# A change to a kernel

A Trainium2 kernel in raw Bass. Each change is traced through the code before it is run; then its result is given, and at the end why.

## The inputs

The reference program's inputs, by name, type and shape:

~~~text
L0_attn_x: float32 [16, 512, 128]
L0_attn_M_init: float32 [128, 128]
L0_attn_eta_w: float32 [128]
L0_attn_eta_b: float32 [1]
L0_attn_alpha_w: float32 [128]
L0_attn_alpha_b: float32 [1]
L0_attn_gate_w: float32 [128]
L0_attn_gate_b: float32 [1]
L0_attn_vg_w1: float32 [128, 128]
L0_attn_vg_w2: float32 [128, 128]
L0_ffn_Wq: float32 [128, 128]
L0_ffn_bq: float32 [128]
L0_ffn_Wk: float32 [128, 128]
L0_ffn_bk: float32 [128]
L0_ffn_Wv: float32 [128, 128]
L0_ffn_bv: float32 [128]
L0_ffn_Wo: float32 [128, 128]
L0_ffn_bo: float32 [128]
L0_ffn_router_w: float32 [128, 1]
L0_ffn_router_b: float32 [1]
L0_ffn_W1: float32 [4, 128, 512]
L0_ffn_b1: float32 [4, 512]
L0_ffn_W2: float32 [4, 512, 128]
L0_ffn_b2: float32 [4, 128]
L0_ffn_ln1_g: float32 [128]
L0_ffn_ln1_b: float32 [128]
L0_ffn_ln2_g: float32 [128]
L0_ffn_ln2_b: float32 [128]
~~~

## The kernel

This version passes the check below. Parts that the changes do not touch are left out, as marked.

~~~python
from collections import namedtuple
from contextlib import ExitStack
import concourse.bass as bass
from concourse import mybir
F32 = mybir.dt.float32
BF16 = mybir.dt.bfloat16
I32 = mybir.dt.int32
ACT = mybir.ActivationFunctionType
ALU = mybir.AluOpType
AX = mybir.AxisListType
P = 128
EPS = 1e-5
N_HEAD = 16
SPLIT = 3
SHIFTS = 2
# ... lines 16 to 25 left out
def memory_program(nc, io, x_tok, vg_t, ident, ones, steady, later_loads, later_constants):
    B, S, D = io.x.shape
    TILES = B * S // P
    CH = 64
    NCH = S // CH
    HALVES = P // CH
    TPB = S // P
    CW = CH + 1
    G = 2
    GB = B // G
    QUARTERS = 4
    STRIP = 32
    STRIPS = P // STRIP
    TQ = TILES // QUARTERS
    with ExitStack() as ctx:
        def sb(name, shape, dt=F32):
# ... lines 42 to 60 stand in the diff
            vareps = sb2("vareps", [P, TILES])
            rstd = sb2("rstd", [P, TILES])
            neghalf = sb2("neghalf", [P, TILES])
# ... lines 64 to 91 stand in the diff
            rstd_done = sem2("rstd_done")
            xn_done = sem2("xn_done")
            sumsq_step = sem2("sumsq_step")
            kinv_done = sem2("kinv_done")
            key_w_done = sem2("key_w_done")
            t_done = sem2("t_done")
            xhat_done = sem2("xhat_done")
            wt_done = sem2("wt_done")
# ... lines 100 to 117 stand in the diff
            def _(sp):
                for q in range(QUARTERS):
                    sp.dma_start(x_tok[:, quarter(q), :], x_rows[:, quarter(q), :]).then_inc(x_in[q], 16)
                later_loads(sp)
            @block.scalar
            def _(act):
                for n, w in enumerate((io.M_init, io.vg_w1, io.vg_w2)):
                    act.dma_start(raw_w[:, n, :], w).then_inc(w_in, 16)
                for n, (w, b) in enumerate(((io.eta_w, io.eta_b), (io.alpha_w, io.alpha_b), (io.gate_w, io.gate_b))):
# ... lines 127 to 157 stand in the diff
                pool.memset(ident[:], 0.0).then_inc(consts, 1)
# ... lines 159 to 165 stand in the diff
                pool.affine_select(out=halfmask[:, 0:1], in_=halfmask[:, 0:1], compare_op=ALU.is_ge, fill=0.0,
                                   base=CH - 1, pattern=[[0, 1]], channel_multiplier=-1).then_inc(consts, 1)
# ... lines 168 to 177 stand in the diff
                    pool.tensor_tensor(rstd[:, at], vareps[:, at], neghalf[:, at], ALU.pow).then_inc(rstd_done, 1)
                    pool.wait_ge(rstd_done, q + 1)
                    pool.tensor_tensor(sumsq[:, 0, at], meanvar[:, at, 1], rstd[:, at], ALU.mult).then_inc(sumsq_step, 1)
                    pool.wait_ge(sumsq_step, 3 * q + 1)
                    pool.tensor_tensor(sumsq[:, 1, at], sumsq[:, 0, at], rstd[:, at], ALU.mult).then_inc(sumsq_step, 1)
                    pool.wait_ge(sumsq_step, 3 * q + 2)
                    pool.tensor_scalar(sumsq[:, 2, at], sumsq[:, 1, at], float(D), 1e-10, ALU.mult, ALU.max)\
                        .then_inc(sumsq_step, 1)
                    pool.wait_ge(sumsq_step, 3 * q + 3)
# ... lines 187 to 302 stand in the diff
            def sems(name):
                return [c3.enter_context(nc.semaphore(f"{name}{g}")) for g in range(G)]
            y = sb3("y", [P, G, GB, CH])
            hid = sb3("hid", [P, G, GB * CH])
# ... lines 307 to 311 left out
            mta = sb3("mta", [P, B, D])
# ... lines 313 to 317 left out
            scale = sb3("scale", [P, G, GB])
            keep = sb3("keep", [P, G, GB])
            half = sb3("half", [P, GB])
# ... lines 321 to 327 stand in the diff
            err_done, errs_done, diag_done, spread_mm, keep_done, mta_done, ssq_done = (
                sems(n) for n in ("err_done", "errs_done", "diag_done", "spread_mm", "keep_done", "mta_done", "ssq_done"))
            norm_mm, norm_c, norm_done, ninv_a, ninv_b, scale_done = (
                sems(n) for n in ("norm_mm", "norm_c", "norm_done", "ninv_a", "ninv_b", "scale_done"))
            block = c3.enter_context(nc.Block())
            HB = GB // 2
            def y_part(g, lo, hi):
                return ps_y[g][:, :, 0:HB * CW].rearrange("p k (b t) -> p k b t", t=CW)[:, :, :, lo:hi]
            def steps(engine, body):
                body(0, True, False)
                with engine.Fori(1, NCH - 1) as c:
                    body(c, False, False)
                body(NCH - 1, False, True)
            def at(c):
# ... lines 342 to 348 stand in the diff
                def keep_running(n):
                    for _ in range(n):
                        pe.matmul(ps_h[1][:, GB:512], steady[:, 0:P], steady[:, GB:512], start=True, stop=True)
                def sums(g, c):
                    pe.wait_ge(hsum_done[g], c + 1)
                    pe.matmul(ps_h[g][:, 0:GB], w2t[:], hsum[:, g], start=True, stop=True).then_inc(hs_mm[g], 1)
                def body(c, first, last):
                    for g in range(G):
                        if not first:
                            pe.wait_ge(ssq_done[g], c * GB)
                            pe.matmul(ps_h[g][:, 0:GB], ones[:], ssq[:, g, :], start=True, stop=True).then_inc(norm_mm[g], 1)
# ... lines 360 to 366 stand in the diff
                    for g in range(G):
                        pe.wait_ge(y_done[g], c + 1)
                        pe.matmul(ps_h[g][:], w1t[:], y[:, g].rearrange("p b t -> p (b t)"), start=True, stop=True)\
# ... lines 370 to 375 left out
                    else:
                        for g in range(G):
# ... lines 378 to 380 left out
                            for k in range(2):
                                mm = pe.matmul(ps_y[g][:, k, :], ones[:],
                                               diag[:, g, k * HB:(k + 1) * HB, :].rearrange("p b d -> p (b d)"),
                                               start=True, stop=True)
                                mm.then_inc(spread_mm[g], 1)
# ... lines 386 to 390 left out
            def _(act):
                def squared_norms(g, c):
                    act.wait_ge(norm_mm[g], c)
                    act.activation(norm2[:, g], ps_h[g][:, 0:GB], ACT.Copy).then_inc(norm_c[g], 1)
                def body(c, first, last):
                    if not first:
                        for g in range(G):
                            for b in range(GB):
# ... lines 399 to 401 left out
                                if b >= 2:
                                    act.wait_ge(ssq_done[g], c * GB + (b - 1 - GB))
                                act.activation(sq[:, g, b % 2, :], mt[:, g * GB + b, :], ACT.Square,
# ... lines 405 to 413 stand in the diff
                            kept = act.activation(mta[:, b, :], mt[:, b, :], ACT.Copy, scale=factor)
                        kept.then_inc(mta_done[0], 1)
                    for g in range(G):
                        act.wait_ge(h_mm[g], c + 1)
                        if not first:
                            act.wait_ge(v_mm[g], c)
                        act.activation(hid[:, g], ps_h[g][:], ACT.Silu).then_inc(h_done[g], 1)
# ... lines 421 to 427 stand in the diff
                            pool.wait_ge(norm_c[g], c)
# ... lines 429 to 435 stand in the diff
                            factor = keep[:, 1]
# ... lines 437 to 449 stand in the diff
                    dve.tensor_tensor(vg_t[:, g * GB:(g + 1) * GB, bass.ds(c * CH, CH)],
                                      ps_v[g][:].rearrange("p (b t) -> p b t", t=CH), y[:, g], ALU.add)\
                       .then_inc(v_done[g], 1)
                def body(c, first, last):
                    for g in range(G):
                        if not first:
# ... lines 456 to 465 left out
                        if first:
                            dve.tensor_copy(out_y, y_part(g, 0, CH)).then_inc(y_done[g], 1)
                            dve.tensor_copy(out_lead, y_part(g, CH, CW)).then_inc(lead_done[g], 1)
                        else:
# ... lines 470 to 477 left out
                            dve.tensor_tensor(out_lead, y_part(g, CH, CW), s, ALU.mult).then_inc(lead_done[g], 1)
                    def error(g):
# ... lines 480 to 487 left out
                        dve.tensor_tensor(diag[:, g], ident[:].rearrange("p (a d) -> p a d", a=1).broadcast_to([P, GB, D]),
                                          err_s[:, g].rearrange("p (b a) -> p b a", a=1).broadcast_to([P, GB, D]),
                                          ALU.mult).then_inc(diag_done[g], 1)
                    def update(g):
                        dve.wait_ge(mta_done[g], c + 1)
                        if not first:
                            dve.wait_ge(ssq_done[g], c * GB)
                        for b in range(GB):
                            if b % HB == 0:
# ... lines 497 to 503 stand in the diff
                            dve.wait_ge(h_done[g], c + 1)
                            dve.tensor_reduce(hsum[:, g], hid[:, g].rearrange("p (b t) -> p b t", t=CH), AX.X, ALU.add)\
                               .then_inc(hsum_done[g], 1)
# ... lines 507 to 513 left out
def attention_program(nc, io, x_tok, vg_t, ident, ones, steady, rows_dram, SEG, row_w, count, passed_by, loaded, experts_of):
    B, S, D = io.x.shape
# ... lines 516 to 519 left out
    PAIRS = H // 2
    LOADS = 14 + 12 + 2 * io.W1.shape[0]
    QUADS = H // 4
    STACKED = QUADS - 1
# ... lines 524 to 534 left out
    VW = VALUE_W
    RING = 4
    E = io.W1.shape[0]
# ... lines 538 to 554 left out
    def wait(engine, semaphore, value):
        if value.__class__ is not int or value > 0:
            engine.wait_ge(semaphore, value)
            if engine.engine == mybir.EngineType.SP:
                engine.sem_inc(sp_passed, 1)
    def steps(engine, body, last=LAST):
# ... lines 561 to 564 left out
    sp_passed, pool_passed, _ = passed_by
    with ExitStack() as ctx:
        def sb(name, shape, dt=F32):
            return ctx.enter_context(nc.sbuf_tensor("a_" + name, shape, dt))
        def sem(name):
            return ctx.enter_context(nc.semaphore("a_" + name))
        wq, wk, wv, wo, bqk, rows_b, router_b, bv_col, w_in, ks, vaug, set_up = loaded
        bv_rep = sb("bv_rep", [P, P])
        w_room = sb("w_room", [P, S])
        stats = sb("stats", [P, T, 6])
# ... lines 575 to 577 left out
        rstd = sb("rstd", [P, T])
# ... lines 579 to 596 left out
        halves = sb("halves", [P, 4, T])
# ... lines 598 to 616 left out
        ps_o = ctx.enter_context(nc.psum_tensor("ps_o", [P, S], F32))
        ps_m = ctx.enter_context(nc.psum_tensor("ps_m", [P, S], F32))
        consts = sem("consts")
        bv_done = sem("bv_done")
        bias_mm = sem("bias_mm")
        bias_done = sem("bias_done")
        misc_full = sem("misc_full")
        misc_free = sem("misc_free")
        stat_done = sem("stat_done")
# ... lines 626 to 679 left out
        def spread(ap):
            return ap.rearrange("p (t a) -> p t a", a=1).broadcast_to([P, T, D])
# ... lines 682 to 696 left out
        def _(sp):
# ... lines 698 to 767 left out
        def _(pe):
            pe.wait_ge(w_in, 16 * LOADS)
            def keep_running(n):
                for _ in range(n):
                    pe.matmul(ps_s[:, 0, :], steady[:, 0:P], steady[:], start=True, stop=True)
            def bias():
# ... lines 774 to 777 left out
            def misc(i, r, name):
# ... lines 779 to 781 left out
                if name == "vg":
                    for t in tiles:
                        mm = pe.transpose(ps_m[:, t], vg_t[:, i + 2, t], ident[:])
                elif name == "z":
                    wait(pe, z_done, 2 * (i + 3))
                    for n, t in enumerate(tiles):
                        mm = pe.transpose(ps_m[:, t], z[:, n, :], ident[:])
# ... lines 789 to 1266 left out
class Experts:
    def __init__(self, ctx, nc, io, ident, rows_dram, seg, row_w, block_w, count, passed_by, ln_gb, biases_all, out, room,
                 neghalf, banks, scattered, sent):
        B, S, D = io.x.shape
        E, _, F = io.W1.shape
        self.io, self.out, self.ident, self.rows_dram, self.count = io, out, ident, rows_dram, count
# ... lines 1273 to 1275 left out
        self.D, self.E, self.N = D, E, B * S
# ... lines 1277 to 1280 left out
        self.ROWS = ROWS = 4
# ... lines 1282 to 1285 left out
        def sb(name, shape, dt=F32):
            return ctx.enter_context(nc.sbuf_tensor("e_" + name, shape, dt))
# ... lines 1288 to 1294 left out
        at = ROWS * wide
# ... lines 1296 to 1301 left out
        at = PAIR * FT * block_w
# ... lines 1303 to 1319 left out
        self.first = sb("first", [P, LATE])
        self.table = sb("table", [P, 2, self.NB], I32)
        self.work = sb("work", [P, 3, LATE])
        self.biases = [sb(f"biases{r}", [P, 1, FT + 1]) for r in range(RING)]
        self.stats = sb("stats", [P, T, 6])
        self.mv = sb("mv", [P, T, 2])
        self.vareps = sb("vareps", [P, T])
        self.rstd = sb("rstd", [P, T])
        self.ids = [sb(f"ids{r}", [P, T], I32) for r in range(RING)]
        self.ps_f, self.ps_a, self.ps_y, self.ps_b = banks
        self.consts = sem("consts")
# ... lines 1331 to 1343 left out
        self.stat_done = sem("stat_done")
# ... lines 1345 to 1391 left out
    def sp_load(self, sp, j):
        io, E, block_w = self.io, self.E, self.block_w
        at, w, r = slice(j, j + 1), j % self.RING, j % self.ROWS
# ... lines 1395 to 1403 left out
        if j >= self.ROWS:
            sp.wait_ge(self.result_done, j + 1 - self.ROWS)
# ... lines 1406 to 1408 left out
    def sp_pad_behind(self, sp):
        E, seg, block_w, T = self.E, self.seg, self.block_w, self.T
        sp.wait_ge(self.consts, 6)
# ... lines 1412 to 1421 left out
    def pe_turn(self, pe, j):
        r = j % self.ROWS
        pe.wait_ge(self.rows_in[r], 16 * (j // self.ROWS + 1))
        self.wait(pe, self.xt_done, j)
        for t in range(self.T):
            mm = pe.transpose(self.ps_a[:, t * P:(t + 1) * P], self.rows[r][:, t, 0:self.D], self.ident[:])
        mm.then_inc(self.xt_mm, 1)
# ... lines 1429 to 1437 left out
    def pe_layer2(self, pe, j):
        FT = self.FT
        self.wait(pe, self.y_done, j)
        for f in range(FT):
# ... lines 1442 to 1444 left out
            mm = pe.matmul(self.ps_y, self.w2[j % self.RING][:, f, :], self.hid[j % self.PAIR][:, f, :], start=(f == 0), stop=(f == FT - 1))
        mm.then_inc(self.y_mm, 1)
    def pe_back(self, pe, j):
        pe.wait_ge(self.y_done, j + 1)
        self.wait(pe, self.r_done, j)
        for t in range(self.T):
            mm = pe.transpose(self.ps_b[:, t * P:(t + 1) * P], self.y_t[j % self.PAIR][:, t * P:(t + 1) * P], self.ident[:])
        mm.then_inc(self.back_mm, 1)
# ... lines 1453 to 1456 left out
    def act_inputs(self, act, j):
        act.wait_ge(self.xt_mm, j + 1)
        self.wait(act, self.hid_mm, (j - 1) * self.FT)
        act.activation(self.x_t[j % self.PAIR], self.ps_a, ACT.Copy).then_inc(self.xt_done, 1)
# ... lines 1461 to 1470 left out
    def act_end(self, act, j):
# ... lines 1472 to 1475 left out
        act.activation(self.y_t[j % self.PAIR], self.ps_y, ACT.Identity,
                       bias=self.biases[j % self.RING][:, 0, self.FT:self.FT + 1])\
# ... lines 1478 to 1481 left out
    def chain(self, dve, ins):
        ins.then_inc(self.step, 1)
# ... lines 1484 to 1490 left out
    def table_of(self, lo, hi):
        NBL = hi - lo
        return (NBL, self.block_no[:, 0:NBL], self.passed_e[:, 0:NBL, :], self.expert[:, 0:NBL], self.first[:, 0:NBL],
                self.work[:, :, 0:NBL])
    def dve_table_experts(self, dve, lo, hi, ahead):
        NBL, no, passed_e, expert, first, work = self.table_of(lo, hi)
# ... lines 1497 to 1503 left out
    def dve_table_rows(self, dve, lo, hi):
        NBL, no, passed_e, expert, first, work = self.table_of(lo, hi)
# ... lines 1506 to 1511 left out
        dve.tensor_scalar(self.table[:, 0, lo:hi], expert, float(self.E - 1), None, ALU.min).then_inc(self.table_done, 1)
    def dve_early(self, dve):
        E, filled, blocks_i, n, ends, taken = self.E, self.filled, self.blocks_i, self.n_blocks, self.ends, self.taken
        dve.wait_ge(self.consts, 4)
# ... lines 1516 to 1540 left out
    def dve_block(self, dve, j, meanwhile=None):
        T, D = self.T, self.D
        r = j % self.RING
        rows, r_in, stats, mv, tn = self.rows[j % self.ROWS], self.r_in, self.stats, self.mv, self.tn
# ... lines 1545 to 1552 left out
        for t in range(T):
            dve.bn_stats(stats[:, t, :], r_in[:, t, :]).then_inc(self.stat_done, 1)
        dve.wait_ge(self.stat_done, T * (j + 1))
        dve.sem_inc(self.dve_passed, 1)
        for t in range(T):
            dve.bn_aggr(mv[:, t, :], stats[:, t, :]).then_inc(self.mean_done, 1)
# ... lines 1559 to 1564 left out
        for t in range(T):
            dve.tensor_scalar(tn[:, t, :], r_in[:, t, :], mv[:, t, 0:1], self.rstd[:, t:t + 1],
                              ALU.subtract, ALU.mult).then_inc(self.tn_done, 1)
# ... lines 1568 to 1573 left out
def program(nc, io, out):
    B, S, D = io.x.shape
    E = io.W1.shape[0]
    TILES = B * S // P
# ... lines 1578 to 1580 left out
    with ExitStack() as ctx:
        ident = ctx.enter_context(nc.sbuf_tensor("ident", [P, P], F32))
        ones = ctx.enter_context(nc.sbuf_tensor("ones", [P, P], F32))
        count = ctx.enter_context(nc.sbuf_tensor("count", [P, E], F32))
        passed_by = [ctx.enter_context(nc.semaphore(f"{engine}_passed")) for engine in ("sp", "pool", "dve")]
        sent = [ctx.enter_context(nc.semaphore(f"sent{r}")) for r in range(3)]
        rows_dram = nc.dram_tensor("rows", (E * SEG + (E - 1) * BLOCK_W, ROW_W), F32, kind="Internal").ap()
        ln_gb = ctx.enter_context(nc.sbuf_tensor("ln_gb", [P, 2, D], F32))
        FT = io.W1.shape[2] // P
        biases_all = ctx.enter_context(nc.sbuf_tensor("biases_all", [P, E, FT + 1], F32))
        with ExitStack() as tokens:
            x_tok = tokens.enter_context(nc.sbuf_tensor("x_tok", [P, TILES, D], F32))
            vg_t = tokens.enter_context(nc.sbuf_tensor("vg_t", [P, B, S], F32))
            wq, wk, wv, wo = (tokens.enter_context(nc.sbuf_tensor(n, [P, D], F32)) for n in ("wq", "wk", "wv", "wo"))
            bqk, rows_b, router_b, bv_col = (tokens.enter_context(nc.sbuf_tensor(n, shape, F32)) for n, shape in (
                ("bqk", [P, 2]), ("rows_b", [P, 5, D]), ("router_b", [P, 1]), ("bv_col", [P, 1])))
            params_in = tokens.enter_context(nc.semaphore("params_in"))
            heads, tiles, head_w = N_HEAD, S // P, D // N_HEAD
            ks = [tokens.enter_context(nc.sbuf_tensor(f"ks{r}", [P, heads // 2, S], BF16)) for r in range(2)]
            vaug = [tokens.enter_context(nc.sbuf_tensor(f"vaug{r}", [P, tiles, heads, VALUE_W], F32)) for r in range(2)]
            minus = tokens.enter_context(nc.sbuf_tensor("minus", [SHIFTS, S], BF16))
            steady = tokens.enter_context(nc.sbuf_tensor("steady", [P, S], BF16))
            set_up = tokens.enter_context(nc.semaphore("set_up"))
# ... lines 1604 to 1613 stand in the diff
                        pool.memset(vaug[r][:, :, h, one:one + 1], 1.0).then_inc(set_up, 1)
            def later_loads(sp):
                for own, w in ((wq, io.Wq), (wk, io.Wk)):
# ... lines 1617 to 1630 left out
                sp.dma_start(rows_b[:, 4, :], io.router_w.rearrange("d a -> a d").broadcast_to([P, D])).then_inc(params_in, 16)
                sp.dma_start(router_b[:], on_all(io.router_b, 1)).then_inc(params_in, 16)
                sp.dma_start(ln_gb[:, 0, :], on_all(io.ln2_g, D)).then_inc(params_in, 16)
                sp.dma_start(ln_gb[:, 1, :], on_all(io.ln2_b, D)).then_inc(params_in, 16)
                for e in range(E):
# ... lines 1636 to 1642 stand in the diff
                        sp.dma_start(ks[r][first:first + SHIFTS, :, :],
                                     minus[:].rearrange("p (a t) -> p a t", a=1).broadcast_to([SHIFTS, heads // 2, S]))\
                          .then_inc(set_up, 16)
            memory_program(nc, io, x_tok, vg_t, ident, ones, steady, later_loads, later_constants)
            def experts_of(inner, room, neghalf, banks, scattered):
                return Experts(inner, nc, io, ident, rows_dram, SEG, ROW_W, BLOCK_W, count, passed_by, ln_gb, biases_all, out,
                               room, neghalf, banks, scattered, sent)
            attention_program(nc, io, x_tok, vg_t, ident, ones, steady, rows_dram, SEG, ROW_W, count, passed_by,
# ... lines 1651 to 1664 left out
~~~

## The check

Each version is built for the chip and then run in the instruction-level simulator with its race detector on. The run must end, and the outputs must be finite and agree with the reference within bounds. A version can fail by a data race, a semaphore race, a deadlock, NaN or inf, wrong values, a read of memory that it has not written, or a refusal by the build. The simulator fills memory that was never written with NaN and refuses most reads of bytes that still belong to an earlier tile.

## Change 1, to the kernel above

~~~diff
--- before.py
+++ after.py
@@ -42,19 +42,22 @@
             return ctx.enter_context(nc.sbuf_tensor(name, shape, dt))
         def sem(name):
             return ctx.enter_context(nc.semaphore(name))
-        xhat = sb("xhat", [P, B, NCH, CW])
-        key = sb("key", [P, B, NCH])
+        xhat = sb("xhat", [P, B, NCH, CW + 1])
         mt = sb("mt", [P, B, D])
         coef_keep = sb("coef_keep", [P, NCH, B])
         coef_err = sb("coef_err", [P, NCH, B])
         w1t = sb("w1t", [P, D])
         w2t = sb("w2t", [P, D])
-        minit_t = sb("minit_t", [P, D])
         with ExitStack() as c2:
             def sb2(name, shape, dt=F32):
                 return c2.enter_context(nc.sbuf_tensor(name, shape, dt))
             def sem2(name):
                 return c2.enter_context(nc.semaphore(name))
+            TILE_W = HALVES * (CW + 1)
+            ROWS = STRIP // 2
+            GATES = B // STRIPS
+            KINDS = 2 * STRIPS
+            MEANS = KINDS * GATES * NCH
             xn = vg_t[:].rearrange("p b (j d) -> p (b j) d", d=D)
             stats = sb2("stats", [P, TILES, 6])
             meanvar = sb2("meanvar", [P, TILES, 2])
@@ -64,28 +67,30 @@
             sumsq = sb2("sumsq", [P, 3, TILES])
             kinv = sb2("kinv", [P, TILES])
             halfmask = sb2("halfmask", [P, HALVES])
-            key_w = sb2("key_w", [P, TILES, 2, HALVES])
+            turn = sb2("turn", [P, 2, TQ, HALVES, CW + 1])
             vecs = sb2("vecs", [P, 3])
             gate_rep = sb2("gate_rep", [P, P])
-            token_rep = sb2("token_rep", [P, 2, STRIP])
-            strips = sb2("strips", [P, STRIPS])
-            select = sb2("select", [P, STRIPS, P])
+            token_rep = sb2("token_rep", [P, STRIP])
+            strips = sb2("strips", [P, KINDS])
+            kinds = sb2("kinds", [P, 2])
             strip_bias = sb2("strip_bias", [P, 1])
-            sig_sum = sb2("sig_sum", [P, B // 2, NCH])
+            sig_sum = sb2("sig_sum", [P, GATES, NCH])
+            sig_parts = sb2("sig_parts", [P, KINDS, GATES * NCH])
             biases = sb2("biases", [P, 3])
             raw_w = sb2("raw_w", [P, 3, D])
-            sig = sb2("sig", [P, B // 2, S])
+            sig = sb2("sig", [P, GATES, S])
             gate = sb2("gate", [P, B, NCH])
             alpha = sb2("alpha", [P, B, NCH])
             eta = sb2("eta", [P, B, NCH])
-            ps_t = c2.enter_context(nc.psum_tensor("ps_t", [P, 2, S], F32))
+            rest = sb2("rest", [P, B, NCH])
+            ps_t = c2.enter_context(nc.psum_tensor("ps_t", [P, 4, 512], F32))
             ps_g = c2.enter_context(nc.psum_tensor("ps_g", [P, 2, S], F32))
-            ps_k = c2.enter_context(nc.psum_tensor("ps_k", [P, TILES, 2, HALVES], F32))
-            ps_w = c2.enter_context(nc.psum_tensor("ps_w", [P, 4, P], F32))
-            ps_b = c2.enter_context(nc.psum_tensor("ps_means", [P, STRIPS, B // 2, NCH], F32))
+            ps_w = c2.enter_context(nc.psum_tensor("ps_w", [P, 3, P], F32))
+            ps_b = c2.enter_context(nc.psum_tensor("ps_means", [P, 512], F32))
             x_in = [sem2(f"x_in{q}") for q in range(QUARTERS)]
             w_in = sem2("w_in")
             consts = sem2("consts")
+            turn_set = sem2("turn_set")
             stat_done = sem2("stat_done")
             mean_done = sem2("mean_done")
             vareps_done = sem2("vareps_done")
@@ -100,18 +105,17 @@
             wt_copied = sem2("wt_copied")
             rep_done = sem2("rep_done")
             gates_mm = sem2("gates_mm")
-            bias_done = sem2("bias_done")
+            bias_step = sem2("bias_step")
             sum_done = sem2("sum_done")
+            parts_done = sem2("parts_done")
             sig_done = sem2("sig_done")
             means_mm = sem2("means_mm")
-            key_mm = sem2("key_mm")
-            key_done = sem2("key_done")
             gate_mm = sem2("gate_mm")
             gate_done = sem2("gate_done")
             coef_step = sem2("coef_step")
             block = c2.enter_context(nc.Block())
             x_rows = io.x.rearrange("b s d -> (b s) d").rearrange("(i p) d -> p i d", p=P)
-            REPS = 3 + STRIPS
+            SEQS = TQ // TPB
             def quarter(q):
                 return slice(q * TQ, (q + 1) * TQ)
             @block.sync
@@ -127,31 +131,28 @@
                     act.dma_start(vecs[:, n:n + 1], column(w)).then_inc(w_in, 16)
                     act.dma_start(biases[:, n:n + 1], on_all(b, 1)).then_inc(w_in, 16)
                 act.wait_ge(w_in, 16 * 9)
-                for k in range(STRIPS):
-                    strip = slice(k * STRIP, (k + 1) * STRIP)
-                    act.activation(strip_bias[strip, :], biases[strip, k % 2:k % 2 + 1], ACT.Copy).then_inc(bias_done, 1)
-                def spread(b, r):
+                act.wait_ge(consts, 2)
+                for n in range(2):
+                    act.activation(token_rep[:, n * ROWS:(n + 1) * ROWS], ones[:, 0:ROWS], ACT.Copy, scale=vecs[:, n:n + 1])\
+                       .then_inc(rep_done, 1)
+                act.activation(gate_rep[:], ones[:], ACT.Copy, scale=vecs[:, 2:3]).then_inc(rep_done, 1)
+                def spread(b):
                     act.wait_ge(t_done, b + 1)
-                    at = slice(b, b + 1) if b.__class__ is int else bass.ds(b, 1)
-                    act.activation(xhat[:, at, :, 0:CH], ps_t[:, r, :].rearrange("p (a c t) -> p a c t", a=1, t=CH),
+                    r = 2 * (b % 2)
+                    act.activation(xhat[:, b].rearrange("p (k c) w -> p k (c w)", k=2), ps_t[:, r:r + 2, 0:2 * TILE_W],
                                    ACT.Copy).then_inc(xhat_done, 1)
-                for r in range(2):
-                    spread(r, r)
-                act.wait_ge(bias_done, STRIPS)
-                with nc.scalar.Fori(0, B // 4 - 1) as h:
-                    for r in range(2):
-                        for rr in range(2):
-                            spread(h * 4 + (2 * r + rr + 2), rr)
-                        act.wait_ge(gates_mm, h * 2 + (r + 1))
-                        act.activation(sig[:, bass.ds(h * 2 + r, 1), :], ps_g[:, r:r + 1, :], ACT.Sigmoid,
-                                       bias=strip_bias[:]).then_inc(sig_done, 1)
-                for rr in range(2):
-                    spread(B - 2 + rr, rr)
-                for m in (B // 2 - 2, B // 2 - 1):
+                def sigmoid(m):
                     act.wait_ge(gates_mm, m + 1)
                     act.activation(sig[:, m, :], ps_g[:, m % 2, :], ACT.Sigmoid, bias=strip_bias[:]).then_inc(sig_done, 1)
+                for b in range(B):
+                    spread(b)
+                    if b == STRIPS:
+                        act.wait_ge(bias_step, 4)
+                    if b >= STRIPS and b % STRIPS == 0:
+                        sigmoid(b // STRIPS - 1)
+                sigmoid(GATES - 1)
                 act.wait_ge(gate_mm, 1)
-                act.activation(gate[:].rearrange("p b c -> p (b c)"), ps_w[:, 3, :], ACT.Sigmoid,
+                act.activation(gate[:].rearrange("p b c -> p (b c)"), ps_t[:, 0, 0:P], ACT.Sigmoid,
                                bias=biases[:, 2:3]).then_inc(gate_done, 1)
             @block.gpsimd
             def _(pool):
@@ -159,7 +160,7 @@
                 pool.memset(ones[:], 1.0).then_inc(consts, 1)
                 pool.memset(neghalf[:], -0.5).then_inc(consts, 1)
                 pool.memset(halfmask[:], 1.0 / CH).then_inc(consts, 1)
-                pool.memset(strips[:], 1.0 / (CH * STRIP)).then_inc(consts, 1)
+                pool.memset(strips[:], 1.0 / (CH * ROWS)).then_inc(consts, 1)
                 pool.wait_ge(consts, 5)
                 pool.affine_select(out=ident[:], in_=ident[:], compare_op=ALU.not_equal, fill=1.0, base=0,
                                    pattern=[[-1, P]], channel_multiplier=1).then_inc(consts, 1)
@@ -168,10 +169,11 @@
                 pool.affine_select(out=halfmask[:, 1:2], in_=halfmask[:, 1:2], compare_op=ALU.is_ge, fill=0.0,
                                    base=-CH, pattern=[[0, 1]], channel_multiplier=1).then_inc(consts, 1)
                 pool.affine_select(out=strips[:], in_=strips[:], compare_op=ALU.is_ge, fill=0.0, base=0,
-                                   pattern=[[-STRIP, STRIPS]], channel_multiplier=1).then_inc(consts, 1)
+                                   pattern=[[-ROWS, KINDS]], channel_multiplier=1).then_inc(consts, 1)
                 pool.wait_ge(consts, 9)
-                pool.affine_select(out=strips[:], in_=strips[:], compare_op=ALU.is_ge, fill=0.0, base=STRIP - 1,
-                                   pattern=[[STRIP, STRIPS]], channel_multiplier=-1).then_inc(consts, 1)
+                pool.affine_select(out=strips[:], in_=strips[:], compare_op=ALU.is_ge, fill=0.0, base=ROWS - 1,
+                                   pattern=[[ROWS, KINDS]], channel_multiplier=-1).then_inc(consts, 1)
+                pool.memset(steady[:], 1.0).then_inc(consts, 1)
                 for q in range(QUARTERS):
                     at = quarter(q)
                     pool.wait_ge(vareps_done, q + 1)
@@ -187,116 +189,132 @@
                     pool.tensor_tensor(kinv[:, at], sumsq[:, 2, at], neghalf[:, at], ALU.pow).then_inc(kinv_done, 1)
                     halves = halfmask[:].rearrange("p (a h) -> p a h", a=1).broadcast_to([P, TQ, HALVES])
                     pool.wait_ge(kinv_done, q + 1)
-                    pool.tensor_tensor(key_w[:, at, 0, :], kinv[:, at].rearrange("p (i a) -> p i a", a=1)
+                    if q >= 2:
+                        pool.wait_ge(t_done, SEQS * (q - 1))
+                    pool.tensor_tensor(turn[:, q % 2, :, :, CW], kinv[:, at].rearrange("p (i a) -> p i a", a=1)
                                        .broadcast_to([P, TQ, HALVES]), halves, ALU.mult).then_inc(key_w_done, 1)
                     pool.wait_ge(key_w_done, 2 * q + 1)
-                    pool.tensor_tensor(key_w[:, at, 1, :], halves, key_w[:, at, 0, :], ALU.subtract).then_inc(key_w_done, 1)
+                    pool.tensor_tensor(turn[:, q % 2, :, :, CH], halves, turn[:, q % 2, :, :, CW], ALU.subtract)\
+                        .then_inc(key_w_done, 1)
                 later_constants(pool)
             @block.tensor
             def _(pe):
-                def mean_keys(b):
-                    pe.wait_ge(key_w_done, 2 * (b * TPB // TQ) + 2)
-                    for i in range(b * TPB, (b + 1) * TPB):
-                        mm = pe.matmul(ps_k[:, i].rearrange("p k h -> p (k h)"), xn[:, i, :],
-                                       key_w[:, i].rearrange("p k h -> p (k h)"), start=True, stop=True)
-                    if b == B - 1:
-                        mm.then_inc(key_mm, 1)
+                def keep_running(n, columns=ps_b[:, 256:512]):
+                    for _ in range(n):
+                        pe.matmul(columns, steady[:, 0:P], steady[:, 0:256], start=True, stop=True)
                 def gates(m):
-                    pe.wait_ge(xhat_done, 2 * m + 2)
+                    pe.wait_ge(xhat_done, STRIPS * (m + 1))
                     if m == 0:
-                        pe.wait_ge(rep_done, REPS)
+                        pe.wait_ge(rep_done, 3)
                     if m >= 2:
                         pe.wait_ge(sig_done, m - 1)
                     for k in range(STRIPS):
-                        mm = pe.matmul(ps_g[k * STRIP:(k + 1) * STRIP, m % 2, :], token_rep[:, k % 2, :],
-                                       xhat[:, 2 * m + k // 2, :, 0:CH], start=True, stop=True)
+                        mm = pe.matmul(ps_g[k * STRIP:(k + 1) * STRIP, m % 2, :], token_rep[:],
+                                       xhat[:, STRIPS * m + k, :, 0:CH], start=True, stop=True)
                     mm.then_inc(gates_mm, 1)
-                pe.wait_ge(consts, 10)
+                pe.wait_ge(consts, 11)
+                pe.wait_ge(stat_done, TQ)
+                keep_running(12)
+                pe.wait_ge(w_in, 16 * 9)
+                for n in range(3):
+                    mm = pe.transpose(ps_w[:, n, :], raw_w[:, n, :], ident[:])
+                mm.then_inc(wt_done, 1)
+                keep_running(20)
+                pe.wait_ge(turn_set, 2)
                 for b in range(B):
-                    pe.wait_ge(xn_done, b + 1)
+                    q = b // SEQS
+                    if b % SEQS == 0:
+                        pe.wait_ge(key_w_done, 2 * q + 2)
                     if b >= 2:
                         pe.wait_ge(xhat_done, b - 1)
                     for j in range(TPB):
-                        mm = pe.transpose(ps_t[:, b % 2, j * P:(j + 1) * P], xn[:, b * TPB + j, :], ident[:])
+                        i = b * TPB + j
+                        pe.wait_ge(xn_done, i + 1)
+                        mm = pe.matmul(ps_t[:, 2 * (b % 2) + j // 2, (j % 2) * TILE_W:(j % 2 + 1) * TILE_W], xn[:, i, :],
+                                       turn[:, q % 2, i % TQ].rearrange("p h w -> p (h w)"), start=True, stop=True)
+                        if q < 2 or j % 2:
+                            keep_running(1)
                     mm.then_inc(t_done, 1)
-                    if b == 0:
-                        pe.wait_ge(w_in, 16 * 9)
-                        for n in range(3):
-                            mm = pe.transpose(ps_w[:, n, :], raw_w[:, n, :], ident[:])
-                        mm.then_inc(wt_done, 1)
-                    else:
-                        mean_keys(b - 1)
-                        if b % 2 == 0:
-                            gates(b // 2 - 1)
-                mean_keys(B - 1)
-                gates(B // 2 - 1)
-                pe.wait_ge(key_done, 2)
-                pe.matmul(ps_w[:, 3, :], gate_rep[:], key[:].rearrange("p b c -> p (b c)"), start=True, stop=True)\
-                  .then_inc(gate_mm, 1)
-                pe.wait_ge(sum_done, 2)
-                for k in range(STRIPS):
-                    mm = pe.matmul(ps_b[:, k].rearrange("p m c -> p (m c)"), select[:, k, :],
-                                   sig_sum[:].rearrange("p m c -> p (m c)"), start=True, stop=True)
-                mm.then_inc(means_mm, 1)
+                    if b > SEQS and b % SEQS == 1:
+                        gates(b // SEQS - 1)
+                gates(GATES - 1)
+                pe.wait_ge(xhat_done, B)
+                pe.matmul(ps_t[:, 0, 0:P], gate_rep[:], xhat[:, :, :, CW], start=True, stop=True).then_inc(gate_mm, 1)
+                keep_running(16, ps_t[:, 1, 0:256])
+                pe.wait_ge(parts_done, 1)
+                pe.matmul(ps_b[:, 0:MEANS], ones[:], sig_parts[:].rearrange("p k n -> p (k n)"), start=True, stop=True)\
+                  .then_inc(means_mm, 1)
+                keep_running(12, ps_t[:, 1, 0:256])
             @block.vector
             def _(dve):
-                def statistics(q):
-                    dve.wait_ge(x_in[q], 16)
-                    for i in range(q * TQ, (q + 1) * TQ):
-                        dve.bn_stats(stats[:, i, :], x_tok[:, i, :]).then_inc(stat_done, 1)
+                def statistic(i):
+                    dve.bn_stats(stats[:, i, :], x_tok[:, i, :]).then_inc(stat_done, 1)
+                def variances(q):
                     for i in range(q * TQ, (q + 1) * TQ):
                         dve.wait_ge(stat_done, i + 1)
                         dve.bn_aggr(meanvar[:, i, :], stats[:, i, :]).then_inc(mean_done, 1)
                     dve.wait_ge(mean_done, (q + 1) * TQ)
                     dve.tensor_scalar(vareps[:, quarter(q)], meanvar[:, quarter(q), 1], EPS, None, ALU.add)\
                        .then_inc(vareps_done, 1)
-                def normalise(q):
+                def normalise(i):
+                    dve.tensor_scalar(xn[:, i, :], x_tok[:, i, :], meanvar[:, i, 0:1], rstd[:, i:i + 1],
+                                      ALU.subtract, ALU.mult).then_inc(xn_done, 1)
+                dve.wait_ge(consts, 6)
+                for n in range(2):
+                    dve.tensor_copy(turn[:, n, :, :, 0:CH], ident[:].rearrange("p (a h t) -> p a h t", a=1, h=HALVES)
+                                    .broadcast_to([P, TQ, HALVES, CH])).then_inc(turn_set, 1)
+                dve.wait_ge(consts, 10)
+                dve.tensor_reduce(kinds[:], strips[:].rearrange("p (k n) -> p n k", n=2), AX.X, ALU.add).then_inc(bias_step, 1)
+                dve.wait_ge(bias_step, 1)
+                dve.tensor_scalar(kinds[:], kinds[:], float(CH * ROWS), None, ALU.mult).then_inc(bias_step, 1)
+                for q in range(2):
+                    dve.wait_ge(x_in[q], 16)
+                    for i in range(q * TQ, (q + 1) * TQ):
+                        statistic(i)
+                    variances(q)
+                dve.wait_ge(w_in, 16 * 9)
+                dve.wait_ge(bias_step, 2)
+                dve.tensor_tensor(kinds[:], kinds[:], biases[:, 0:2], ALU.mult).then_inc(bias_step, 1)
+                dve.wait_ge(bias_step, 3)
+                dve.tensor_reduce(strip_bias[:], kinds[:], AX.X, ALU.add).then_inc(bias_step, 1)
+                for q in range(QUARTERS):
+                    ahead = q + 2 if q + 2 < QUARTERS else None
                     dve.wait_ge(rstd_done, q + 1)
-                    for i in range(q * TQ, (q + 1) * TQ):
-                        ins = dve.tensor_scalar(xn[:, i, :], x_tok[:, i, :], meanvar[:, i, 0:1], rstd[:, i:i + 1],
-                                                ALU.subtract, ALU.mult)
-                        if i % TPB == TPB - 1:
-                            ins.then_inc(xn_done, 1)
-                statistics(0)
-                for q in range(QUARTERS):
-                    if q < QUARTERS - 1:
-                        statistics(q + 1)
-                    normalise(q)
-                    if q == 0:
-                        dve.wait_ge(wt_done, 1)
-                        for n, w in enumerate((minit_t, w1t, w2t)):
-                            dve.tensor_copy(w[:], ps_w[:, n, :]).then_inc(wt_copied, 1)
-                        dve.tensor_scalar(gate_rep[:], ones[:], vecs[:, 2:3], None, ALU.mult).then_inc(rep_done, 1)
-                        for n in range(2):
-                            dve.tensor_scalar(token_rep[:, n, :], ones[:, 0:STRIP], vecs[:, n:n + 1], None, ALU.mult)\
-                               .then_inc(rep_done, 1)
-                        for k in range(STRIPS):
-                            dve.tensor_scalar(select[:, k, :], ones[:], strips[:, k:k + 1], None, ALU.mult)\
-                               .then_inc(rep_done, 1)
-                for part in range(2):
-                    at = slice(part * B // 4, (part + 1) * B // 4)
-                    dve.wait_ge(sig_done, (part + 1) * B // 4)
-                    dve.tensor_reduce(sig_sum[:, at], sig[:, at].rearrange("p m (c t) -> p m c t", t=CH), AX.X, ALU.add)\
+                    if ahead is not None:
+                        dve.wait_ge(x_in[ahead], 16)
+                    for n in range(TQ):
+                        normalise(q * TQ + n)
+                        if ahead is not None:
+                            statistic(ahead * TQ + n)
+                    if ahead is not None:
+                        variances(ahead)
+                dve.wait_ge(wt_done, 1)
+                dve.tensor_copy(mt[:], ps_w[:, 0:1, :].broadcast_to([P, B, D])).then_inc(wt_copied, 1)
+                for n, w in ((1, w1t), (2, w2t)):
+                    dve.tensor_copy(w[:], ps_w[:, n, :]).then_inc(wt_copied, 1)
+                for lo, hi in ((0, GATES - 1), (GATES - 1, GATES)):
+                    dve.wait_ge(sig_done, hi)
+                    dve.tensor_reduce(sig_sum[:, lo:hi], sig[:, lo:hi].rearrange("p m (c t) -> p m c t", t=CH), AX.X, ALU.add)\
                        .then_inc(sum_done, 1)
-                dve.wait_ge(key_mm, 1)
-                means = ps_k[:].rearrange("p (b i) k h -> p k b i h", b=B)
-                dve.tensor_copy(key[:].rearrange("p b (i h) -> p b i h", h=HALVES), means[:, 0]).then_inc(key_done, 1)
-                dve.tensor_copy(xhat[:, :, :, CH].rearrange("p b (i h) -> p b i h", h=HALVES), means[:, 1])\
-                   .then_inc(key_done, 1)
+                dve.wait_ge(sum_done, 2)
+                dve.tensor_tensor(sig_parts[:], strips[:].rearrange("p (k a) -> p k a", a=1)
+                                  .broadcast_to([P, KINDS, GATES * NCH]),
+                                  sig_sum[:].rearrange("p (a m) c -> p a (m c)", a=1).broadcast_to([P, KINDS, GATES * NCH]),
+                                  ALU.mult).then_inc(parts_done, 1)
+                dve.wait_ge(gate_done, 1)
+                dve.tensor_scalar(rest[:], gate[:], -1.0, 1.0, ALU.mult, ALU.add).then_inc(coef_step, 1)
                 dve.wait_ge(means_mm, 1)
-                sigmoids = ps_b[:].rearrange("p (j n) m c -> p n m j c", n=2)
-                dve.tensor_scalar(eta[:].rearrange("p (m j) c -> p m j c", j=2), sigmoids[:, 0], 0.2, None, ALU.mult)\
+                sigmoids = ps_b[:, 0:MEANS].rearrange("p (j n m c) -> p n m j c", n=2, m=GATES, c=NCH)
+                dve.tensor_scalar(alpha[:].rearrange("p (m j) c -> p m j c", j=STRIPS), sigmoids[:, 1], 0.5, 0.5, ALU.mult,
+                                  ALU.add).then_inc(coef_step, 1)
+                dve.tensor_scalar(eta[:].rearrange("p (m j) c -> p m j c", j=STRIPS), sigmoids[:, 0], 0.2, None, ALU.mult)\
                    .then_inc(coef_step, 1)
-                dve.tensor_scalar(alpha[:].rearrange("p (m j) c -> p m j c", j=2), sigmoids[:, 1], 0.5, 0.5, ALU.mult,
-                                  ALU.add).then_inc(coef_step, 1)
-                dve.wait_ge(gate_done, 1)
                 dve.wait_ge(coef_step, 2)
+                dve.tensor_tensor(alpha[:], gate[:], alpha[:], ALU.mult).then_inc(coef_step, 1)
+                dve.wait_ge(coef_step, 3)
                 dve.tensor_tensor(coef_err[:].rearrange("p c b -> p b c"), gate[:], eta[:], ALU.mult).then_inc(coef_step, 1)
-                dve.tensor_tensor(alpha[:], gate[:], alpha[:], ALU.mult).then_inc(coef_step, 1)
                 dve.wait_ge(coef_step, 4)
-                dve.tensor_scalar(gate[:], gate[:], -1.0, 1.0, ALU.mult, ALU.add).then_inc(coef_step, 1)
-                dve.wait_ge(coef_step, 5)
-                dve.tensor_tensor(coef_keep[:].rearrange("p c b -> p b c"), gate[:], alpha[:], ALU.add).then_inc(coef_step, 1)
+                dve.tensor_tensor(coef_keep[:].rearrange("p c b -> p b c"), rest[:], alpha[:], ALU.add).then_inc(coef_step, 1)
         with ExitStack() as c3:
             def sb3(name, shape, dt=F32):
                 return c3.enter_context(nc.sbuf_tensor(name, shape, dt))
@@ -321,7 +339,7 @@
             ps_y = [c3.enter_context(nc.psum_tensor(f"ps_y{g}", [P, 2, 512], F32)) for g in range(G)]
             ps_h = [c3.enter_context(nc.psum_tensor(f"ps_h{g}", [P, 512], F32)) for g in range(G)]
             ps_v = [c3.enter_context(nc.psum_tensor(f"ps_v{g}", [P, 512], F32)) for g in range(G)]
-            start_done = c3.enter_context(nc.semaphore("start_done"))
+            half_set = c3.enter_context(nc.semaphore("half_set"))
             mt_done, y_mm, y_done, lead_done, h_mm, h_done, hsum_done, hs_mm, v_mm, v_done = (
                 sems(n) for n in ("mt_done", "y_mm", "y_done", "lead_done", "h_mm", "h_done", "hsum_done", "hs_mm",
                                   "v_mm", "v_done"))
@@ -342,7 +360,6 @@
                 return slice(c, c + 1) if c.__class__ is int else bass.ds(c, 1)
             @block.tensor
             def _(pe):
-                pe.wait_ge(start_done, 2)
                 def second(g, c):
                     pe.wait_ge(h_done[g], c + 1)
                     pe.matmul(ps_v[g][:], w2t[:], hid[:, g], start=True, stop=True).then_inc(v_mm[g], 1)
@@ -360,7 +377,7 @@
                             pe.wait_ge(mt_done[g], c * GB)
                         for b in range(GB):
                             mm = pe.matmul(ps_y[g][:, b // HB, (b % HB) * CW:(b % HB + 1) * CW], mt[:, g * GB + b, :],
-                                           xhat[:, g * GB + b, at(c), :], start=True, stop=True)
+                                           xhat[:, g * GB + b, at(c), 0:CW], start=True, stop=True)
                             if g == 0 and b % HB == HB - 1 and not first:
                                 keep_running(1)
                         mm.then_inc(y_mm[g], 1)
@@ -405,9 +422,7 @@
                                                accum_out=ssq[:, g, b:b + 1]).then_inc(ssq_done[g], 1)
                         squared_norms(1, c)
                     if not last:
-                        if first:
-                            act.wait_ge(start_done, 2)
-                        else:
+                        if not first:
                             act.wait_ge(keep_done[0], c)
                         for b in range(GB):
                             factor = coef_keep[:, 0, b:b + 1] if first else keep[:, 0, b:b + 1]
@@ -421,7 +436,7 @@
                 steps(nc.scalar, body)
             @block.gpsimd
             def _(pool):
-                pool.memset(half[:], 0.5).then_inc(start_done, 1)
+                pool.memset(half[:], 0.5).then_inc(half_set, 1)
                 def body(c, first, last):
                     if not first:
                         for g in range(G):
@@ -429,7 +444,6 @@
                             pool.tensor_tensor(norm[:, g], norm2[:, g], half[:], ALU.pow).then_inc(norm_done[g], 1)
                     if not last:
                         if first:
-                            pool.wait_ge(start_done, 2)
                             factor = coef_keep[:, 0, GB:2 * GB]
                         else:
                             pool.wait_ge(keep_done[1], c)
@@ -437,13 +451,10 @@
                         pool.tensor_tensor(mta[:, GB:2 * GB, :], mt[:, GB:2 * GB, :],
                                            factor.rearrange("p (b a) -> p b a", a=1).broadcast_to([P, GB, D]),
                                            ALU.mult).then_inc(mta_done[1], 1)
-                pool.wait_ge(start_done, 1)
+                pool.wait_ge(half_set, 1)
                 steps(nc.gpsimd, body)
             @block.vector
             def _(dve):
-                dve.wait_ge(start_done, 1)
-                dve.tensor_copy(mt[:], minit_t[:].rearrange("p (a d) -> p a d", a=1).broadcast_to([P, B, D]))\
-                   .then_inc(start_done, 1)
                 def outputs(g, c, done):
                     dve.wait_ge(v_mm[g], done)
                     dve.wait_ge(y_done[g], done)
@@ -497,7 +508,7 @@
                                 dve.wait_ge(spread_mm[g], c * 2 + (b // HB + 1))
                             dve.scalar_tensor_tensor(
                                 out=mt[:, g * GB + b, :], in0=ps_y[g][:, b // HB, (b % HB) * D:(b % HB + 1) * D],
-                                scalar=key[:, g * GB + b, at(c)], in1=mta[:, g * GB + b, :],
+                                scalar=xhat[:, g * GB + b, at(c), CW], in1=mta[:, g * GB + b, :],
                                 op0=ALU.mult, op1=ALU.add).then_inc(mt_done[g], 1)
                     if not last:
                         for g in range(G):
@@ -1604,10 +1615,9 @@
             zeroed = tokens.enter_context(nc.semaphore("zeroed"))
             def later_constants(pool):
                 pool.memset(minus[:], -1.0).then_inc(zeroed, 1)
-                pool.memset(steady[:], 1.0).then_inc(zeroed, 1)
                 for r in range(2):
                     pool.memset(vaug[r][:], 0.0).then_inc(zeroed, 1)
-                pool.wait_ge(zeroed, 4)
+                pool.wait_ge(zeroed, 3)
                 for r in range(2):
                     for h in range(heads):
                         one = 3 * head_w + h // 4 if h < 12 else 0
@@ -1636,7 +1646,7 @@
                     sp.dma_start(biases_all[:, e, 0:FT], io.b1[e].rearrange("(f p) -> p f", p=P),
                                  allow_slow_non_contiguous=True).then_inc(params_in, 16)
                     sp.dma_start(biases_all[:, e, FT:FT + 1], column(io.b2[e])).then_inc(params_in, 16)
-                sp.wait_ge(zeroed, 4)
+                sp.wait_ge(zeroed, 3)
                 for r in range(2):
                     for hh in range(2):
                         first = P // 2 * hh + PRODUCTS * head_w
~~~

### Trace

1. Hunks in order.
 - Buffers: `xhat` rows widen from 65 to 66. `key`, `minit_t`, `key_w`, `select` go; `turn`, `kinds`, `sig_parts`, `rest` come. `sig` and `sig_sum` shrink. PSUM `ps_t` becomes four banks, `ps_k` goes.
 - Semaphores: `turn_set`, `bias_step`, `parts_done` come; `bias_done`, `key_mm`, `key_done` go.
 - ACT: builds `token_rep` and `gate_rep`, unrolls spread and sigmoid.
 - Pool: `strips` in 16-row kinds, `steady` memset, key weights into `turn`.
 - PE: matmul by `turn` replaces transpose plus mean keys; filler matmuls.
 - DVE: `turn` set-up, interleaved statistics, `mt` filled early, new coefficient order.
 - Second block: `start_done` becomes `half_set`; `key` reads become `xhat[..., CW]`.
 - `zeroed` target falls from 4 to 3.

2. Sizes. `gate` viewed as `(b c)` filled 128 columns of `ps_w[:, 3, :]`, with D=128, S=512, CH=64, NCH=8, so B=16. Then TILES=64, TQ=16, TPB=4, SEQS=4, GATES=4, ROWS=16, KINDS=8, MEANS=256, TILE_W=132. SBUF growth in this scope: `turn` adds 16896 B; `sig` frees 8192, `select` 2048, `key_w` 1024. Net growth is about 6 KiB, and the total cannot be formed from the printed lines.

3. PSUM: `ps_t` 4 banks, `ps_g` 2, `ps_w` 1536 B, `ps_means` 2048 B. Would `ps_means` straddle a bank if placed straight after 1536 B? In the passing code, tight placement would put `ps_k` and the first columns of `ps_w` in one bank. DVE copied `ps_w` to `minit_t` while PE wrote `ps_k` in `mean_keys`, and no wait kept them apart. The Trainium skill calls such a pair a collision, and the check counts it. That points to bank-sized placement: 4+2+1+1 = 8 banks, exactly full. The allocator itself is unseen, so a small doubt remains.

4. `consts`: five memsets give 5, ident's select 6, halfmask 7 and 8, strips 9 and 10, `steady` 11. ACT waits 2 before reading `ones`; DVE waits 6 for ident and 10 for `strips`; PE waits 11. Could another increment meet 2 early? All come from Pool; each core takes instructions in turn, and an instruction completes once all eight finish (the Trainium skill, GPSIMD Engine Reference). The second memset is therefore done no later than the third, and 6 cannot precede `pool.wait_ge(consts, 5)`. Closed.

5. `strips[p,k]` is 1/1024 for p in 16k..16k+15. `kinds` sums alternate k, giving 1/1024 where (p//16)%2==n; times 1024 gives 1. The product with `biases[:, 0:2]`, summed, gives eta's bias on the first 16 rows of each strip and alpha's on the next 16. `token_rep` has columns 0:16 eta and 16:32 alpha, which agrees. `bias_step` runs 1,2,3,4 with a wait before each dependent read; ACT waits 4 before the first sigmoid.

6. `turn[:, n, :, :, 0:CH]` takes ident as (h t): column t of half h selects token 64h+t. Pool writes column 65 as kinv times mask and column 64 as mask minus that. These were the old key and lead weights. The matmul gives [D, 132] per tile: two chunks of 66. Spread reads banks r, r+1, columns 0:264, into `(k c) w` with k=2; tile j is at bank j//2, offset 132·(j%2), hence chunk 2j+h. Every column of `xhat` is written. Later `0:CW` takes tokens plus lead, and `CW` takes the key, as a [P,1] scalar. Correct.

7. Reuse of `turn`: at q=2 Pool waits t_done ≥ 4, meaning sequences 0..3, all users of slot 0; at q=3 it waits 8, the users of slot 1. PE waits `turn_set` 2 and key_w_done 2q+2. The DVE columns 0:64 and Pool columns 64, 65 do not overlap. Although `keep_running(1)` follows the last tile, `mm.then_inc(t_done, 1)` is attached to the data matmul, since `mm` was bound before the filler.

8. `ps_t` reuse: b≥2 waits xhat_done b-1, so spread(b-2) has finished; ACT reads one bank pair while PE writes the other. Fillers write `ps_b[:, 256:512]`, whose bank no engine reads until means_mm.

9. Deadlock between ACT and PE? ACT at b=4 blocks in sigmoid(0) on gates_mm 1. PE at b=5 needs xhat_done 4, met by spreads 0..3, then issues gates(0), needing xhat_done 4 and rep_done 3. At b=8 sigmoid(1) needs gates(1), after PE's b=9, which needs xhat_done 8: met. At b=12, PE's b=13 needs 12: met, and gates(2) needs sig_done 1. At the end gates(3) needs xhat_done 16 and sig_done 2; ACT reaches spread(15) without further waits. No cycle.

10. DVE, Pool and PE together: DVE does the statistics of quarters 0 and 1, then normalises q while measuring q+2. `stat_done` counts reach 16(q+1) in order. rstd_done 3 comes after Pool's quarter 1; rstd_done 4 comes after Pool's quarter 2, which needs t_done 4, which needs xn_done 16 and key_w_done 2, both earlier. PE's w_in and DVE's w_in waits depend only on nine DMAs, 144. `xn_done` now increments per tile and PE waits i+1. No cycle.

11. Tail: the gate matmul writes `ps_t[:, 0, 0:P]` after xhat_done 16, so bank 0 is free. ACT reads bank 0 while filler writes bank 1. The means matmul waits parts_done 1, and nothing reads that bank before means_mm 1. The closing filler goes to bank 1 of `ps_t` again. `sig_parts` summed by `ones` gives one mean per (k,m,c), k=2j+n; the views place batch 4m+j, matching `xhat[:, STRIPS*m+k]` in the gates.

12. Coefficients: rest 1, alpha 2, eta 3. Wait 2 precedes the in-place alpha product (4), wait 3 precedes `coef_err` (5), wait 4 precedes `coef_keep` (6). `rest` is 1-gate taken before use and `gate` is no longer overwritten. The skill warns that DVE's DRAIN does not order a read after a write; each pair here has its wait.

13. Second block: PE, ACT and Pool drop `start_done` 2 and read `mt` and `coef_keep` at once. What orders them? DVE's writes come in the previous `nc.Block`. The passing code's `pool.memset(half[:], 0.5)` had no wait, PSUM of the first scope was reused there, and `start_done` never covered `w1t`'s reader through wt_copied. The first reads of `mt` and `coef_keep` and the reuse of memory rest on the block's end joining the engines; the diff adds more readers to that same join. `half` keeps its own wait, `half_set` 1. `mt` comes from `ps_w[:, 0:1, :]` after wt_done 1, the transposed `M_init`, as before.

14. `steady` is now written at consts 11, before PE's first filler, and the later blocks follow. `zeroed`: minus 1, vaug 2, total 3, matching both waits. Left-out lines hold no printed waiter on 4.

15. Forecast: the data flow, counts and reuse close. The riskiest new access is PE's first read of `mt` without a semaphore, closed by the boundary after `block = c2.enter_context(nc.Block())`; next is the full PSUM, step 3. Neither yields a failure on the printed lines, so a pass is expected.

Verdict before the run: it passes the check (chance of passing: 87 in 100).

### Result

The version passed the check. It also gave the right result on a Trainium2 chip.

## Why change 1 passed

A near version failed with a data race:

~~~text
PsumBankConflict: PSUM bank conflict (core 0): PE WRITE(ps_w) and the earlier DVE READ(ps_w) both use PSUM bank 6, partitions 0-31, and nothing orders them: the earlier instruction is DVE instruction #205 and engine PE is only synchronized with DVE instructions through #202.
Prior Instruction I-844 : DVE TensorCopy out=[dt.float32@w2t_set:[[128, 128], [1, 128]]] in=[dt.float32@ps_w_set+256:[[512, 128], [1, 128]]]  update:S[wt_copied]++1
[cut]
~~~

From that version to this one:

~~~diff
--- before.py
+++ after.py
@@ -86,5 +86,5 @@
             ps_t = c2.enter_context(nc.psum_tensor("ps_t", [P, 4, 512], F32))
             ps_g = c2.enter_context(nc.psum_tensor("ps_g", [P, 2, S], F32))
-            ps_w = c2.enter_context(nc.psum_tensor("ps_w", [P, 4, P], F32))
+            ps_w = c2.enter_context(nc.psum_tensor("ps_w", [P, 3, P], F32))
             ps_b = c2.enter_context(nc.psum_tensor("ps_means", [P, 512], F32))
             x_in = [sem2(f"x_in{q}") for q in range(QUARTERS)]
@@ -153,5 +153,5 @@
                 sigmoid(GATES - 1)
                 act.wait_ge(gate_mm, 1)
-                act.activation(gate[:].rearrange("p b c -> p (b c)"), ps_w[:, 3, :], ACT.Sigmoid,
+                act.activation(gate[:].rearrange("p b c -> p (b c)"), ps_t[:, 0, 0:P], ACT.Sigmoid,
                                bias=biases[:, 2:3]).then_inc(gate_done, 1)
             @block.gpsimd
@@ -200,7 +200,7 @@
             @block.tensor
             def _(pe):
-                def keep_running(n):
+                def keep_running(n, columns=ps_b[:, 256:512]):
                     for _ in range(n):
-                        pe.matmul(ps_b[:, 256:512], steady[:, 0:P], steady[:, 0:256], start=True, stop=True)
+                        pe.matmul(columns, steady[:, 0:P], steady[:, 0:256], start=True, stop=True)
                 def gates(m):
                     pe.wait_ge(xhat_done, STRIPS * (m + 1))
@@ -240,10 +240,10 @@
                 gates(GATES - 1)
                 pe.wait_ge(xhat_done, B)
-                pe.matmul(ps_w[:, 3, :], gate_rep[:], xhat[:, :, :, CW], start=True, stop=True).then_inc(gate_mm, 1)
-                keep_running(16)
+                pe.matmul(ps_t[:, 0, 0:P], gate_rep[:], xhat[:, :, :, CW], start=True, stop=True).then_inc(gate_mm, 1)
+                keep_running(16, ps_t[:, 1, 0:256])
                 pe.wait_ge(parts_done, 1)
                 pe.matmul(ps_b[:, 0:MEANS], ones[:], sig_parts[:].rearrange("p k n -> p (k n)"), start=True, stop=True)\
                   .then_inc(means_mm, 1)
-                keep_running(12)
+                keep_running(12, ps_t[:, 1, 0:256])
             @block.vector
             def _(dve):
~~~

The easiest break was the gate matmul. In the near version PE wrote `ps_w[:, 3, :]` while DVE could still be copying the weights out of the same bank. The message names that pair: PE's write, and DVE #205, the `w2t` copy, in bank 6. PE was synchronised with DVE only through #202. No printed PE line waits on `wt_copied`, and the copies now come after all the normalising.

The first kernel had the same shared bank. There the copies stood at `q == 0`, and PE's `pe.wait_ge(key_done, 2)` before the gate matmul came from later DVE instructions. The change removed that wait.

This version writes `ps_t[:, 0, 0:P]` after `pe.wait_ge(xhat_done, B)`, so ACT's spread reads of that bank have ended. `ps_w` shrinks to three slots, and its only PE writes are the transposes before `wt_done`, for which DVE waits. The 16 and 12 fillers go to `ps_t[:, 1, 0:256]`, away from ACT's read of bank 0. The last 12 also avoid DVE's reads of `ps_b`, a likely second conflict in the near version (not run alone). The rule is in the message and in the Trainium skill's PSUM page: two engines' accesses to one bank and quadrant must be ordered, even at disjoint columns.

The trace in hindsight. Step 11 decided it: it found bank 0 free after `xhat_done` 16 and kept the filler in bank 1. It did not weigh the DVE copies out of `ps_w` against a late PE write, the near version's fault.

Step 9 is false in "ACT reaches spread(15) without further waits". After sigmoid(2), ACT still waits `t_done` 14, 15 and 16. PE meets these before gates(3), so there is still no cycle.

Step 13 is wrong that `start_done` never covered `w1t`'s reader. In the first kernel PE waited `start_done` 2, and one of its two increments came from DVE's `mt` copy, which stands after the `w1t` copy in DVE's order. The change removed that cover, but PE's wait on `y_done`, raised by a DVE copy that stands after the `w1t` copy, still comes before the read.

Step 2 took S=512 without naming a printed line. Steps 3 and 13 rested on allocator rounding and on the join at a block's end. The pass supports the join and a fit in space; the message's bank 6 agrees with four banks for `ps_t` and two for `ps_g`.

To carry over. When a change delays an engine's copies out of a PSUM tensor or removes a wait on that engine, check every later PE write to the same bank, other columns included, for a wait that covers those copies.
